# A change to a kernel

A Trainium2 kernel in raw Bass. Each change is traced through the code before it is run; then its result is given, and at the end why.

## The inputs

The reference program's inputs, by name, type and shape:

~~~text
L0_attn_x: float32 [8, 512, 128]
L0_attn_w_in: float32 [128, 128]
L0_attn_log_lambda: float32 [128]
L0_attn_w_out: float32 [128, 128]
L0_attn_D_skip: float32 [128]
L0_attn_ln1_g: float32 [128]
L0_attn_ln1_b: float32 [128]
L0_attn_ln2_g: float32 [128]
L0_attn_ln2_b: float32 [128]
L0_attn_w1: float32 [256, 128]
L0_attn_b1: float32 [256]
L0_attn_w2: float32 [128, 256]
L0_attn_b2: float32 [128]
L0_ffn_router_w: float32 [8, 128]
L0_ffn_w1: float32 [8, 256, 128]
L0_ffn_w2: float32 [8, 128, 256]
L1_attn_Wq: float32 [128, 128]
L1_attn_Wk: float32 [128, 128]
L1_attn_Wv: float32 [128, 128]
L1_attn_Wo: float32 [128, 128]
L1_ffn_gate_w: float32 [128, 8]
L1_ffn_bias: float32 [8]
L1_ffn_up_w: float32 [8, 128, 512]
L1_ffn_up_b: float32 [8, 512]
L1_ffn_down_w: float32 [8, 512, 128]
L1_ffn_down_b: float32 [8, 128]
L1_ffn_sw_up: float32 [128, 512]
L1_ffn_sb_up: float32 [512]
L1_ffn_sw_down: float32 [512, 128]
L1_ffn_sb_down: float32 [128]
~~~

## The kernel

This version passes the check below. Parts that the changes do not touch are left out, as marked.

~~~python
import concourse.bass as bass
from concourse import mybir
from contextlib import ExitStack
F32 = mybir.dt.float32
F32R = mybir.dt.float32r
BF16 = mybir.dt.bfloat16
I32 = mybir.dt.int32
ALU = mybir.AluOpType
ACT = mybir.ActivationFunctionType
AX = mybir.AxisListType
P = 128
B, T = 8, 512
TB = T // P
# ... lines 14 to 17 left out
H, DH = 16, 8
HG = 4
# ... lines 20 to 22 left out
G = H // HG
SLAB = P // HG
# ... lines 25 to 39 left out
def setup(nc, s, A, sem, sb):
# ... lines 41 to 59 left out
    with nc.Block() as block:
# ... lines 61 to 85 left out
        def _(pool):
# ... lines 87 to 90 left out
            pool.memset(s.before[:, :], 1.0).then_inc(cst, 1)
# ... lines 92 to 94 left out
            pool.affine_select(out=s.before[:, :], in_=s.before[:, :], compare_op=ALU.is_gt, fill=0.0, base=0,
# ... lines 96 to 115 left out
            selv = sel[:, :, :].rearrange("p r (g c) -> p r g c", g=HG)
            pool.memset(selv[:, 0, :, DH:2 * DH], -1.0).then_inc(cst2, 1)
            pool.memset(selv[:, 1, :, 2 * DH:3 * DH], -1.0).then_inc(cst2, 1)
            pool.memset(selv[:, 1, :, 3 * DH:3 * DH + 2], 1.0).then_inc(cst2, 1)
            pool.memset(selv[:, 2, :, 3 * DH:3 * DH + 2], 1.0).then_inc(cst2, 1)
        @block.scalar
        def _(act):
            act.wait_ge(evac_v, 2)
            act.activation(lamc[:, 0:1], s.vec[:, LAM:LAM + 1], ACT.Sigmoid).then_inc(lam_in, 1)
            for g in range(0, len(jobs), 2):
# ... lines 126 to 128 left out
                if g == HEADS:
                    turned_in = turned_in.rearrange("p (k h d) -> p k h d", k=2, d=DH)
                act.copy(jobs[g][1], turned_in).then_inc(evac_a, 1)
        @block.vector
        def _(dve):
# ... lines 134 to 156 left out
            chained(dve.tensor_scalar(s.lam[:, :], s.lam[:, :], lamc[:, 0:1], None, ALU.mult))
            chained(dve.tensor_scalar(lamc[:, 1:2], lamc[:, 0:1], -1.0, 1.0, ALU.mult, ALU.add))
            dve.tensor_scalar(win[:, :], nat[:, 0, :], lamc[:, 1:2], None, ALU.mult).then_inc(win_r, 1)
            dve.tensor_scalar(s.dskip[:, :], s.ident[:, :], s.vec[:, DSK:DSK + 1], None, ALU.mult).then_inc(chain, 1)
# ... lines 161 to 218 left out
def lru_block(nc, s, A, sem, sb):
    def pair(name, shape):
        return [sb(f"{name}{k}", shape) for k in range(2)]
    xin, u0, n1, n2, x1 = (pair(n, [P, TB, P]) for n in ("xin", "u0", "n1", "n2", "x1"))
    u1, y, h = (pair(n, [P, T]) for n in ("u1", "y", "h"))
    hm = pair("hm", [P, F0, T])
    st2, mv2 = pair("st2", [P, TB, 6]), pair("mv2", [P, TB, 2])
    zeros, zeros_ready = sb("zeros", [P, ZR * P]), sem("zeros_ready")
    mu, r0, r1, sd2 = (pair(n, [P, TB]) for n in ("mu", "r0", "r1", "sd2"))
    names = ("xin_ready", "cols_ready", "u0_ready", "n1_ready", "u_turned", "u1_ready", "up_ready", "y_ready", "x1_ps", "x1_ready",
             "st2_ready", "mv2_ready", "sd2_ready", "r2_ready", "n2_ready", "x1b_ready", "h_turned", "h_ready", "hid_ready",
             "hm_ready", "mlp_ready", "mlp_read", "x_done")
    q = {n: sem(n + "_l") for n in names}
    bank = lambda k: s.ps[:, 512 * k:512 * k + 512]
    psT, psU, psX, psO = ([bank(2 * n), bank(2 * n + 1)] for n in range(4))
    flat = lambda t: t[:, :, :].rearrange("p j d -> p (j d)")
    def line(eng, turn):
        turn(0, 0, False, True, True)
        with eng.Fori(0, (B - 4) // 2) as i:
            for k in (1, 2):
                turn(2 * i + k, k % 2, True, True, True)
        for t in range(B - 3, B + 1):
            turn(t, t % 2, True, t + 1 < B, t + 2 < B)
    with nc.Block() as block:
        @block.sync
        def _(sp):
            sp.wait_ge(zeros_ready, 1)
            for x in s.xslots:
                sp.dma_start(x.rearrange("(p a n) d -> p a (n d)", a=GS // ZR, n=ZR),
                             zeros[:, :].unsqueeze(1).broadcast_to([P, GS // ZR, ZR * P])).then_inc(s.zeroed, 16)
# ... lines 249 to 255 left out
        def _(dve):
            def first_norm(b, k):
                tiles = bass.ds(TB * b, TB)
                for col, source in ((mu[k][:, :], s.mv[:, tiles, 0]), (r0[k][:, :], s.rstd[:, tiles]), (r1[k][:, :], s.rr[:, tiles])):
                    dve.tensor_copy(col, source).then_inc(q["cols_ready"], 1)
                dve.wait_ge(q["cols_ready"], 3 * b + 3)
                dve.wait_ge(q["xin_ready"], b + 1)
                for j in range(TB):
                    w = dve.tensor_scalar(n1[k][:, j, :], xin[k][:, j, :], mu[k][:, j:j + 1], r1[k][:, j:j + 1],
                                          ALU.subtract, ALU.mult)
                w.then_inc(q["n1_ready"], 1)
            def recurrence(b, k):
                dve.wait_ge(q["up_ready"], b + 1)
                dve.tensor_tensor_scan(y[k][:, :], s.lam[:, :], psU[k], 0.0, ALU.mult, ALU.add).then_inc(q["y_ready"], 1)
# ... lines 270 to 281 left out
            def second_norm(b, k):
# ... lines 283 to 285 left out
                for j in range(TB):
                    w = dve.tensor_scalar(n2[k][:, j, :], x1[k][:, j, :], mv2[k][:, j, 0:1], sd2[k][:, j:j + 1],
                                          ALU.subtract, ALU.mult)
                w.then_inc(q["n2_ready"], 1)
            def finish(b, k):
# ... lines 291 to 295 left out
                dve.tensor_tensor(out, out, x1[k][:, :, :], ALU.add).then_inc(q["x_done"], 1)
                wait_apart(dve, q["x_done"], b + 1)
                batch_stats(dve, s, b, 1)
            def turn(t, k, before, after, later):
                here = not (isinstance(t, int) and t == B)
                if here:
                    residual(t, k)
                if later:
                    first_norm(t + 2, k)
                if here:
                    second_norm(t, k)
                if after:
                    recurrence(t + 1, 1 - k)
                if before:
                    finish(t - 1, 1 - k)
# ... lines 311 to 315 left out
            line(dve, turn)
        @block.gpsimd
        def _(pool):
            def norm(b, k):
                wait_apart(pool, q["cols_ready"], 3 * b + 3)
                wait_apart(pool, q["xin_ready"], b + 1)
                for j in range(TB):
                    w = pool.tensor_scalar(u0[k][:, j, :], xin[k][:, j, :], mu[k][:, j:j + 1], r0[k][:, j:j + 1],
                                           ALU.subtract, ALU.mult)
                w.then_inc(q["u0_ready"], 1)
            def turn(t, k, before, after, later):
                if not (isinstance(t, int) and t == B):
                    pool.wait_ge(q["n2_ready"], t + 1)
                    pool.tensor_tensor(x1[k][:, :, :], x1[k][:, :, :], s.b2row[:, :, :], ALU.add).then_inc(q["x1b_ready"], 1)
                if later:
                    norm(t + 2, k)
# ... lines 332 to 334 left out
            line(pool, turn)
        @block.scalar
        def _(act):
# ... lines 338 to 343 left out
            def turn(t, k, before, after, later):
                if before:
                    act.wait_ge(q["h_turned"], t)
                    act.activation(h[1 - k][:, :], psT[1 - k], ACT.Identity, bias=s.vec[:, B2V:B2V + 1],
                                   scale=s.vec[:, G2:G2 + 1]).then_inc(q["h_ready"], 1)
                if later:
                    act.wait_ge(q["u0_ready"], t + 1)
                    load(t + 2, k)
                if before:
                    act.wait_ge(q["hid_ready"], t)
                    for c, ps in enumerate((psU[1 - k], psX[1 - k])):
                        w = act.activation(hm[1 - k][:, c, :], ps, ACT.Relu, bias=s.vec[:, HB + c:HB + c + 1])
                    w.then_inc(q["hm_ready"], 1)
                if not (isinstance(t, int) and t == B):
                    act.wait_ge(q["mv2_ready"], t + 1)
                    act.activation(sd2[k][:, :], mv2[k][:, :, 1], ACT.Sqrt, bias=s.eps1[:, :]).then_inc(q["sd2_ready"], 1)
                if after:
                    input_(t + 1, 1 - k)
# ... lines 362 to 365 left out
            line(act, turn)
        @block.tensor
        def _(pe):
# ... lines 369 to 376 left out
            def turn(t, k, before, after, later):
                here = not (isinstance(t, int) and t == B)
                if here:
                    pe.wait_ge(q["y_ready"], t + 1)
                    for j in range(TB):
                        o = psX[k][:, j * P:j * P + P]
                        pe.matmul(o, y[k][:, j * P:j * P + P], s.m1T[:, 0:P], start=True, stop=False)
                        w = pe.matmul(o, u1[k][:, j * P:j * P + P], s.dskip[:, :], start=False, stop=True)
                    w.then_inc(q["x1_ps"], 1)
                if before:
                    pe.wait_ge(q["h_ready"], t)
                    pe.wait_ge(q["x1_ready"], t)
                    for c, ps in enumerate((psU[1 - k], psX[1 - k])):
                        w = pe.matmul(ps, s.m1T[:, P + c * P:2 * P + c * P], h[1 - k][:, :], start=True, stop=True)
                    w.then_inc(q["hid_ready"], 1)
                if after:
                    turn_rows(n1, 1 - k, q["n1_ready"], t + 2, q["u_turned"])
                if before:
                    pe.wait_ge(q["hm_ready"], t)
                    pe.wait_ge(q["mlp_read"], t)
                    for j in range(TB):
                        for c in range(F0):
                            w = pe.matmul(psO[1 - k][:, j * P:j * P + P], hm[1 - k][:, c, j * P:j * P + P],
                                          s.m2T[:, c * P:c * P + P], start=(c == 0), stop=(c == F0 - 1))
                    w.then_inc(q["mlp_ready"], 1)
                if after:
                    project(t + 1, 1 - k)
                if here:
                    turn_rows(n2, k, q["n2_ready"], t + 1, q["h_turned"])
            turn_rows(n1, 0, q["n1_ready"], 1, q["u_turned"])
            project(0, 0)
            line(pe, turn)
def normalise(dve, s, nb, mu, r, i, chain, count):
# ... lines 410 to 414 left out
    for j in range(TB):
        m = dve.tensor_scalar(nb[:, j, :], nb[:, j, :], mu[:, j:j + 1], r[:, j:j + 1], ALU.subtract, ALU.mult)
    return m
def route(nc, s, sem, layer):
# ... lines 419 to 428 left out
    with nc.Block() as block:
        @block.vector
        def _(dve):
# ... lines 432 to 455 left out
            rev = s.rev[:, :].unsqueeze(1).broadcast_to(wide)
            bc = lambda t: t.unsqueeze(2).broadcast_to(wide)
            if layer == 1:
                link(dve.tensor_tensor(s.L[:, :, :], s.L[:, :, :],
                                       s.bcast[:, 2 * P:2 * P + E].unsqueeze(1).broadcast_to(wide), ALU.add))
            for k, (top, hot) in enumerate(((s.top[:, 0, :], s.hot[:, 0, :, :]), (s.top[:, 1, :], s.hot[:, 1, :, :]))):
                link(dve.tensor_reduce(top, s.L[:, :, :], AX.X, ALU.max))
                link(dve.tensor_tensor(hot, s.L[:, :, :], bc(top), ALU.is_equal))
                link(dve.tensor_tensor(hot, hot, rev, ALU.mult))
                link(dve.tensor_reduce(s.gt[:, :], hot, AX.X, ALU.max))
                link(dve.tensor_tensor(hot, hot, bc(s.gt[:, :]), ALU.is_equal))
                if k == 0:
                    link(dve.scalar_tensor_tensor(s.L[:, :, :], hot, -BIG, s.L[:, :, :], ALU.mult, ALU.add))
# ... lines 469 to 471 left out
            if layer == 0:
# ... lines 473 to 476 left out
                link(dve.tensor_tensor(s.top[:, 1, :], s.top[:, 1, :], s.top[:, 0, :], ALU.mult))
            else:
# ... lines 479 to 483 left out
                link(dve.tensor_tensor(s.top[:, :, :], s.top[:, :, :], s.gt[:, :].unsqueeze(1).broadcast_to([P, 2, NT]), ALU.mult))
                for k in two:
                    link(dve.tensor_tensor(s.wg[:, k, :, :], s.hot[:, k, :, :], bc(s.top[:, k, :]), ALU.mult))
# ... lines 487 to 492 left out
            link(dve.tensor_tensor_scan(flatC, s.keep[:, 0:GE * GT], psC, 0.0, ALU.mult, ALU.add))
# ... lines 494 to 499 left out
            link(dve.tensor_tensor_scan(s.ends[:, :], s.keep[:, GE * GT:GE * GT + GE], s.tot[:, :], 0.0, ALU.mult, ALU.add))
            link(dve.tensor_tensor(s.tot[:, :], s.ends[:, :], s.tot[:, :], ALU.subtract))
            link(dve.tensor_scalar(s.tot[:, :], s.tot[:, :], float(P), None, ALU.mult))
            link(dve.tensor_tensor(C, C, s.tot[:, :].unsqueeze(2).broadcast_to([P, GE, GT]), ALU.add))
            pos = C.rearrange("p (g e) j -> p g j e", g=NG)
            for k in two:
                hot = by_group(s.hot[:, k, :, :])
                link(dve.tensor_tensor(hot, hot, pos, ALU.mult))
                link(dve.tensor_reduce(s.gt[:, :], s.hot[:, k, :, :], AX.X, ALU.add))
                link(dve.tensor_copy(s.slot[:, k, :], s.gt[:, :]))
            for g in range(NG):
                cmp = s.cmp[0:1, :, :]
                link(dve.tensor_tensor(cmp, s.tileno[0:1, :].unsqueeze(2).broadcast_to([1, GS, E]),
                                       s.ends[0:1, E * g:E * g + E].unsqueeze(1).broadcast_to([1, GS, E]), ALU.is_ge))
# ... lines 514 to 532 left out
        def _(pool):
            pool.sem_inc(xf_done, 2)
            if layer == 1:
                pool.memset(s.gate9[:, :, :], 1.0)
                with pool.Fori(0, B // 2) as i:
                    for k in two:
                        pool.wait_ge(xs_ready, 2 * i + (k + 1))
                        pool.tensor_copy(s.xf[:, bass.ds(T * (2 * i + k), T)], xs[k][:, :]).then_inc(xf_done, 1)
                pool.wait_ge(xf_done, B + 2)
        @block.tensor
        def _(pe):
            def turn(b, k):
                pe.wait_ge(nb_ready, b + 1)
                for j in range(TB):
                    m = pe.transpose(psT[k][:, j * P:j * P + P], nb[k][:, j, :], s.ident[:, :])
                m.then_inc(turned, 1)
# ... lines 549 to 555 left out
            turn(0, 0)
            with pe.Fori(0, B // 2 - 1) as i:
                for k in two:
                    turn(2 * i + (k + 1), 1 - k)
                    logits(2 * i + k, k)
            turn(B - 1, 1)
# ... lines 562 to 565 left out
            pe.matmul(psR, s.before[:, :], Mb, start=True, stop=True)
# ... lines 567 to 581 left out
def combine(dve, s, sums, b, x_done=None):
# ... lines 583 to 589 left out
    gates = s.top[:, :, TB * b:TB * b + TB].rearrange("p k t -> p t k").unsqueeze(3).broadcast_to([P, TB, 2, P])
    link(dve.tensor_tensor(rows, rows, gates, ALU.mult))
# ... lines 592 to 595 left out
    if sums.layer == 1:
        link(dve.tensor_tensor(acc, acc, s.SH[:, TB * b:TB * b + TB, :], ALU.add))
        link(dve.tensor_reduce(s.mu[0][:, :], acc, AX.X, ALU.max, apply_absolute_value=True))
        link(dve.tensor_scalar(s.mu[0][:, :], s.mu[0][:, :], 0.1, 1e-6, ALU.mult, ALU.add))
        link(dve.reciprocal(s.mu[0][:, :], s.mu[0][:, :]))
        link(dve.tensor_scalar(s.mu[0][:, :], s.mu[0][:, :], 0.1, None, ALU.mult))
        link(dve.tensor_tensor(acc, acc, s.mu[0][:, :].unsqueeze(2).broadcast_to([P, TB, P]), ALU.mult))
        dve.tensor_tensor(xs, xs, acc, ALU.add).then_inc(x_done, 1)
        dve.wait_ge(x_done, b + 1)
# ... lines 605 to 607 left out
def experts(nc, s, sem, layer, out=None):
# ... lines 609 to 622 left out
    x_done = None
    if layer == 1:
        gb_ready, gT_ps, gT_ready, sh_ready, sg_done, sy_ready, sy_read, x_done, x_out = (
            sem(n + tag) for n in ("gb_ready", "gT_ps", "gT_ready", "sh_ready", "sg_done", "sy_ready", "sy_read", "x_done", "x_out"))
    NC = F0 if layer == 0 else F1
    bank = lambda k: s.ps[:, 512 * k:512 * k + 512]
# ... lines 629 to 637 left out
    if layer == 0:
        w_turned, w_even, w_odd = (sem(n) for n in ("w_turned", "w_even", "w_odd"))
        for half, W in enumerate((s.w1T[:, :, :].rearrange("p e (c d) -> p (e c) d", c=F0), s.w2T[:, :, :])):
            for c in range(0, E * F0, 4):
                jobs.append(([s.stage[:, E * F0 * half + c + k, :] for k in range(4)],
# ... lines 643 to 645 left out
    with nc.Block() as block:
        @block.sync
        def _(sp):
# ... lines 649 to 677 left out
            if layer == 1:
                for b in range(B):
                    sp.wait_ge(x_done, b + 1)
# ... lines 681 to 739 left out
        def _(dve):
# ... lines 741 to 775 left out
            for i in range(BODIES - LOOSE, BODIES):
# ... lines 777 to 779 left out
                if layer == 1 or i < BODIES - 1:
                    combine(dve, s, sums, i - BODIES + LOOSE, x_done)
            if layer == 1:
                for b in range(GD, B):
# ... lines 784 to 786 left out
                    combine(dve, s, sums, b, x_done)
        @block.tensor
        def _(pe):
# ... lines 790 to 810 left out
            def shared_first(b, c):
                pe.wait_ge(sg_done, NC * b + (c + 1))
                pe.matmul(psH[c % 2], s.swup[:, c * P:c * P + P], s.xf[:, T * b:T * b + T], start=True, stop=True).then_inc(sh_ready, 1)
# ... lines 814 to 834 left out
            def turn(i, r):
                pe.wait_ge(x_load[r], 16 * i + (loaded + 16))
                for j in range(TB):
                    m = pe.transpose(psT[r][:, j * P:j * P + P], xt[r][:, j, :], s.ident[:, :])
                m.then_inc(x_turned, 1)
            def first(i, t):
# ... lines 841 to 860 left out
            def body(i, more):
                for t in range(BT):
                    if t == TB - 1 and more:
                        turn(i + 1, 0)
                    if t == BT - 2 and more:
                        turn(i + 1, 1)
                    if t + 2 < BT:
                        first(i, t + 2)
                    elif more:
                        first(i + 1, t + 2 - BT)
# ... lines 871 to 874 left out
            turn(0, 0)
            turn(0, 1)
            first(0, 0)
            first(0, 1)
# ... lines 879 to 884 left out
def attention(nc, s, sem, sb):
    NCH = 5 * HG // 2
    names = ("nb_ready", "turned", "xs_ready", "p_ps", "high_ready", "p_ready", "v_ps", "v_ready", "vz_ready", "s_ready",
             "s_read", "m_ready", "mh_ready", "mc_ready", "mt_ps", "q2_ready", "w_ready", "e_ready", "cut", "pv_ready", "o_ready", "ot_ps",
             "rd_ready", "a_ready", "at_ps", "af_ready", "wo_ps", "x_done", "slabs", "vz_zero", "ln_in")
    q = {n: sem(n + "_t") for n in names}
    qk_in = [sem(f"qk_in{g}") for g in range(G)]
    kept = [sem(f"kept{k}") for k in range(2)]
    terms = [nc.dram_tensor(f"terms{k}", (B, 3 * P, T), F32, kind="Internal").ap() for k in range(2)]
    Q, KZ = sb("Q", [P, G, T], F32R), sb("KZ", [P, H, T], F32R)
    high, low = [[sb(f"{n}{k}", [P, T], F32R) for k in range(2)] for n in ("high", "low")]
    Vs = sb("Vs", [P, TB, P])
    Vz = sb("Vz", [P, TB, H, SLAB])
    Q2 = [sb(f"Q2{k}", [P, T], F32R) for k in range(2)]
    Mc, identr = sb("Mc", [P, TB, P], F32R), sb("identr", [P, P], F32R)
    Pb = sb("Pb", [P, 2 * NCH, T])
    m = sb("m", [P, H, TB + 2])
    OT, AF, AT = sb("OT", [P, T]), s.xs[1], s.nb[1]
    st_ready, mv_ready, std_ready, done = s.stats_sems
    nb, xs = s.nb[0], s.xs[0]
    bank = lambda k: s.ps[:, 512 * k:512 * k + 512]
    MISC, PV = bank(7), bank(6)
    KEY, QUERY = 0, 1
    WRITES, READS = 16 * 3, 16 * 2 * HG
    units = [((3, 0), (3, 1)), ((3, 2), (3, 3)), ((2, 0), (2, 1)), ((0, 0), (2, 2)), ((1, 0), (1, 1))]
    NU, TWO_TILES = len(units), 3
    chunks = [[(g, 0, 0)] for g in range(HG)] + [[(g, 3, 0), (g, 1, P)] for g in range(HG)]
    chunks += [[(0, 2, 0), (1, 2, 2 * P)], [(2, 2, 0), (3, 2, 2 * P)]]
    where = {(g, kt): (c, col) for c, ch in enumerate(chunks) for g, kt, col in ch}
    slab = lambda g: slice(SLAB * g, SLAB * g + SLAB)
    with nc.Block() as block:
        @block.sync
        def _(sp):
            def keep(b):
                for k, parts in ((KEY, (high, high, low)), (QUERY, (high, low, high))):
                    wait_apart(sp, q["p_ready"], 2 * b + (k + 1))
                    for t, part in enumerate(parts):
                        sp.dma_start(terms[k][bass.ds(b, 1), P * t:P * t + P, :].rearrange("b p t -> (b p) t"),
                                     part[k][:, :].bitcast(F32)).then_inc(kept[k], 16)
            def spread(b, gg, used):
                if gg == 0:
                    for k in (KEY, QUERY):
                        wait_apart(sp, kept[k], WRITES * b + WRITES)
                if used is not None:
                    wait_apart(sp, q["w_ready"], used)
                for g in range(HG):
# ... lines 931 to 937 stand in the diff
                spread(0, gg, None)
            with sp.Fori(0, B - 1) as b:
                keep(b + 1)
                for gg in range(G):
                    spread(b + 1, gg, NCH * G * b + NCH * (gg + 1))
            for gg in range(G):
                sp.wait_ge(qk_in[gg], READS * B)
        @block.gpsimd
        def _(pool):
            def norm_in(b, used):
                wait_apart(pool, q["turned"], used)
                tiles = bass.ds(TB * b, TB)
                pool.tensor_copy(s.mu[0][:, :], s.mv[:, tiles, 0]).then_inc(q["ln_in"], 1)
                pool.tensor_copy(s.r[0][:, :], s.rstd[:, tiles]).then_inc(q["ln_in"], 1)
                pool.tensor_copy(nb[:, :, :], s.X[:, tiles, :]).then_inc(q["ln_in"], 1)
                wait_apart(pool, q["ln_in"], 3 * b + 1)
            def norm_rows(first, end):
                for j in range(first, end):
                    w = pool.tensor_scalar(nb[:, j, :], nb[:, j, :], s.mu[0][:, j:j + 1], s.r[0][:, j:j + 1],
                                           ALU.subtract, ALU.mult)
                if end == TB:
                    w.then_inc(q["nb_ready"], 1)
            def spread(b, used):
# ... lines 961 to 967 stand in the diff
                if part < 2:
                    v = Pb[:, c:c + 4, 0:P * (part + 1)].rearrange("p c (t k) -> p c t k", k=P)
                else:
                    v = Pb[:, c:c + 2, :].rearrange("p c (t k) -> p c t k", k=2 * P)[:, :, :, 0:P]
                pool.affine_select(out=v, in_=v, compare_op=ALU.is_ge, fill=0.0, base=0,
                                   pattern=[[0, 2 if part == 2 else 4], [0, 2 if part else 1], [1, P]], channel_multiplier=-1)\
                    .then_inc(q["cut"], 1)
            def body(b, last, ahead):
                for gg in range(G):
                    n = G * b + gg
                    if gg == 0:
                        spread(b, G * b)
                    cut(n, gg, 0)
                    cut(n, gg, 1)
                    cut(n, gg, 2)
                    if ahead and gg == 1:
                        norm_in(b + 2, b + 2)
                        norm_rows(0, 2)
                    if ahead and gg == 2:
# ... lines 987 to 994 stand in the diff
            spread(0, None)
            for b in range(B // 2, B):
                gather(pool, s, s.sums, b)
                if b == B // 2 + 1:
                    norm_in(2, 2)
                    norm_rows(0, TB)
            pool.wait_ge(done, STDS[3])
            with pool.Fori(1, B - 2) as b:
                body(b, False, True)
            body(B - 2, False, False)
            body(B - 1, True, False)
        @block.vector
        def _(dve):
            dve.sem_inc(q["s_read"], 2)
            dve.tensor_copy(Q[:, :, :].rearrange("p G (t c) -> p (G t) c", c=P),
                            s.zero[:, :].unsqueeze(1).broadcast_to([P, G * TB, P])).then_inc(q["slabs"], 1)
            dve.tensor_copy(KZ[:, :, :].rearrange("p h (t c) -> p (h t) c", c=P),
                            s.zero[:, :].unsqueeze(1).broadcast_to([P, H * TB, P])).then_inc(q["slabs"], 1)
            dve.wait_ge(q["slabs"], 2)
            for g in range(HG):
                rows = slab(g)
                dve.tensor_scalar(KZ[rows, g:H:HG, :].rearrange("p h (t c) -> p h t c", c=P),
                                  s.zero[rows, :].unsqueeze(1).unsqueeze(1).broadcast_to([SLAB, G, TB, P]), s.sgn[rows, 2:3], None, ALU.add)\
                   .then_inc(q["slabs"], 1)
            dve.tensor_copy(identr[:, :], s.ident[:, :])
            dve.tensor_copy(Mc[:, :, :], s.zero[:, :].unsqueeze(1).broadcast_to([P, TB, P])).then_inc(q["slabs"], 1)
# ... lines 1021 to 1023 left out
            def lower(b, k, ps):
                dve.wait_ge(q["high_ready"], 2 * b + (k + 1))
                dve.scalar_tensor_tensor(low[k][:, :], high[k][:, :].bitcast(F32), -1.0, ps, ALU.mult, ALU.add)\
                   .then_inc(q["p_ready"], 1)
            def maxima(n, gg, u):
                dve.wait_ge(q["s_ready"], NU * n + (u + 1))
                odd = (NU * gg + u) % 2
                ps = s.ps[:, 1024 * odd:1024 * odd + 1024]
                top = m[:, HG * gg:HG * gg + HG, :]
                if u == TWO_TILES:
                    tops = top[:, :, 0:3:2].rearrange("p g t -> p t g")
                    w = dve.tensor_reduce(tops, ps.rearrange("p (t g k) -> p t g k", t=2, g=HG), AX.X, ALU.max)
                else:
                    w = dve.tensor_reduce(top[:, :, (TB + 1, 3, TB, None, 1)[u]],
                                          ps.rearrange("p (t g k) -> p g t k", t=2, g=HG), AX.XY, ALU.max)
                w.then_inc(q["s_read"], 1)
            def negate(n, gg):
                dve.wait_ge(q["s_read"], NU * n + (NU + 2))
                top = m[:, HG * gg:HG * gg + HG, :]
                dve.tensor_tensor(top[:, :, 2:4], top[:, :, 2:4], top[:, :, 4:6], ALU.max).then_inc(q["m_ready"], 1)
                dve.wait_ge(q["m_ready"], n + 1)
                mg = top[:, :, 0:TB].rearrange("p h t -> p t h")
                rows = Mc[:, :, :].rearrange("p t (g c) -> p t g c", g=HG)
                hi, lo = rows[:, :, :, 3 * DH], rows[:, :, :, 3 * DH + 1]
                dve.tensor_scalar(hi, mg, -1.0, None, ALU.mult).then_inc(q["mh_ready"], 1)
                dve.wait_ge(q["mh_ready"], n + 1)
                dve.scalar_tensor_tensor(lo, mg, -1.0, hi.bitcast(F32), ALU.mult, ALU.subtract).then_inc(q["mc_ready"], 1)
# ... lines 1051 to 1063 stand in the diff
                out = s.X[:, bass.ds(TB * b, TB), :]
                dve.tensor_tensor(out, out, MISC.rearrange("p (j d) -> p j d", j=TB), ALU.add).then_inc(q["x_done"], 1)
            def next_stats(b):
                wait_apart(dve, q["x_done"], b + 1)
                batch_stats(dve, s, b, 3)
            def body(b, first, last):
                more = not last
                for gg in range(G):
                    n = G * b + gg
                    n1, n2 = gg + 1 < G or more, gg + 2 < G or more
                    g1, g2 = (gg + 1) % G, (gg + 2) % G
                    if n1:
                        maxima(n + 1, g1, 3)
                    if gg == 0 and more:
                        lower(b + 1, KEY, MISC)
                    if gg == 2 and not first:
                        finish(b - 1)
                    if n1:
                        maxima(n + 1, g1, 4)
                        negate(n + 1, g1)
                    if n2:
                        maxima(n + 2, g2, 0)
                    if gg == 0 and more:
                        lower(b + 1, QUERY, MISC)
                    if n2:
                        maxima(n + 2, g2, 1)
                    if n1:
# ... lines 1091 to 1098 stand in the diff
                    elif gg == 3:
                        next_stats(b - 1)
                if first:
                    dve.wait_ge(std_ready, STDS[3])
                    dve.reciprocal(s.rstd[:, EARLY:NT], s.std[:, EARLY:NT]).then_inc(done, 1)
            lower(0, KEY, MISC)
            lower(0, QUERY, PV)
            for u in range(NU):
                maxima(0, 0, u)
            negate(0, 0)
            maxima(1, 1, 0)
            shift(0, 0)
            maxima(1, 1, 1)
            maxima(1, 1, 2)
            body(0, True, False)
# ... lines 1114 to 1120 stand in the diff
        def _(act):
            act.sem_inc(q["e_ready"], 2)
            scale_roots(act, s, 2)
            def to_xs(b):
                act.wait_ge(q["turned"], b + 1)
                act.activation(xs[:, :], MISC, ACT.Identity).then_inc(q["xs_ready"], 1)
            def upper(b, k, ps):
                act.wait_ge(q["p_ps"], 2 * b + (k + 1))
                if not (isinstance(b, int) and b == 0):
                    act.wait_ge(kept[k], WRITES * b)
                act.activation(high[k][:, :], ps, ACT.Identity).then_inc(q["high_ready"], 1)
            def values(b):
                act.wait_ge(q["v_ps"], b + 1)
                act.activation(Vs[:, :, :].rearrange("p j d -> p (j d)"), MISC, ACT.Identity).then_inc(q["v_ready"], 1)
            def exps(n, gg, first, end):
                for c in range(first, end):
                    act.wait_ge(q["w_ready"], NCH * n + (c + 1))
                    if c == 0 and not (isinstance(n, int) and n < 2):
                        act.wait_ge(q["pv_ready"], n - 1)
                    act.activation(Pb[:, NCH * (gg % 2) + c, :], bank(4 + c % 2), ACT.Exp, bias=s.low[:, :], scale=DH ** -0.5)\
                       .then_inc(q["e_ready"], 1)
            def sums(n):
                act.wait_ge(q["pv_ready"], n + 1)
                act.activation(OT[:, :], PV, ACT.Identity).then_inc(q["o_ready"], 1)
            def to_af(b):
                act.wait_ge(q["at_ps"], b + 1)
                act.activation(AF[:, :], MISC, ACT.Identity).then_inc(q["af_ready"], 1)
            def body(b, first, last, ahead):
                for gg in range(G):
                    n = G * b + gg
                    exps(n, gg, 0, 2)
                    if gg == 0 and not last:
                        upper(b + 1, KEY, MISC)
                    if gg == 1 and not first:
                        to_af(b - 1)
# ... lines 1156 to 1162 stand in the diff
                        upper(b + 1, QUERY, MISC)
                    if gg == 3 and ahead:
                        to_xs(b + 2)
                    exps(n, gg, 6, NCH)
            to_xs(0)
            upper(0, KEY, MISC)
            upper(0, QUERY, PV)
            values(0)
            to_xs(1)
            body(0, True, False, True)
            act.wait_ge(mv_ready, 2 * B * 3)
            act.activation(s.std[:, EARLY:NT], s.mv[:, EARLY:NT, 1], ACT.Sqrt, bias=s.eps1[:, :]).then_inc(std_ready, 1)
            with act.Fori(1, B - 2) as b:
                warm(act, s, b + (NG * GS // (2 * TB) - 1), ACT.Exp)
                body(b, False, False, True)
# ... lines 1178 to 1180 left out
            sums(G * B - 1)
            to_af(B - 1)
        @block.tensor
        def _(pe):
            def turn_in(b):
                pe.wait_ge(q["nb_ready"], b + 1)
                for j in range(TB):
                    w = pe.transpose(MISC[:, j * P:j * P + P], nb[:, j, :], s.ident[:, :])
# ... lines 1189 to 1192 left out
            def values_in(b):
                for j in range(TB):
                    w = pe.matmul(MISC[:, j * P:j * P + P], xs[:, j * P:j * P + P], s.m2T[:, 2 * P:3 * P], start=True, stop=True)
                w.then_inc(q["v_ps"], 1)
            def row_scores(n, gg, u, b):
                if u == 0:
                    pe.wait_ge(qk_in[gg], READS * b + READS)
                pe.wait_ge(q["s_read"], NU * n + (u + 1))
                for k, (qt, kt) in enumerate(units[u]):
                    ps = bank(2 * ((NU * gg + u) % 2) + k).rearrange("p (g k) -> p g k", g=HG)
                    last = pe.matmul(ps, Q[:, gg, qt * P:qt * P + P], KZ[:, HG * gg:HG * gg + HG, kt * P:kt * P + P],
                                     start=True, stop=qt != kt)
                    if qt == kt:
                        last = pe.matmul(ps, s.identb[:, :], s.later[:, :].unsqueeze(1).broadcast_to([P, HG, P]),
                                         start=False, stop=True)
                last.then_inc(q["s_ready"], 1)
            def shift(n):
                pe.wait_ge(q["mc_ready"], n + 1)
                for t in range(TB):
                    w = pe.matmul(MISC[:, t * P:t * P + P], Mc[:, t, :], identr[:, :], start=True, stop=True)
                w.then_inc(q["mt_ps"], 1)
            def weights(n, gg, first, end, masked):
                if first == 0:
                    pe.wait_ge(q["q2_ready"], n + 1)
                for c in range(first, end):
                    pe.wait_ge(q["e_ready"], NCH * n + (c + 1))
                    ps = bank(4 + c % 2)
                    for g, kt, col in chunks[c]:
                        w = pe.matmul(ps[:, col:col + T - kt * P], KZ[:, HG * gg + g, kt * P:kt * P + P],
                                      Q2[gg % 2][:, kt * P:T], start=True, stop=not masked)
                        if masked:
                            w = pe.matmul(ps[:, col:col + P], s.identb[:, :], s.laterT[:, :], start=False, stop=True)
# ... lines 1225 to 1231 stand in the diff
                    pe.wait_ge(q["cut"], 3 * n + ({0: 1, 1: 2, 3: 2, 2: 3}[kt] - 3 * G))
# ... lines 1233 to 1248 stand in the diff
            def output(b):
                pe.wait_ge(q["af_ready"], b + 1)
                for j in range(TB):
                    w = pe.matmul(MISC[:, j * P:j * P + P], AF[:, j * P:j * P + P], s.m2T[:, 3 * P:4 * P], start=True, stop=True)
                w.then_inc(q["wo_ps"], 1)
            def body(b, first, last, ahead):
                more = not last
                for gg in range(G):
                    n = G * b + gg
                    n1, n2 = gg + 1 < G or more, gg + 2 < G or more
                    g1, g2 = (gg + 1) % G, (gg + 2) % G
                    b1, b2 = b + (gg + 1) // G, b + (gg + 2) // G
                    before = gg > 0 or not first
                    weights(n, gg, 0, 2, first)
                    if n1:
                        row_scores(n + 1, g1, 4, b1)
                    weights(n, gg, 2, 3, first)
                    if before:
                        sums(n - 1, (gg - 1) % G, b - (gg == 0), 2, first)
                    weights(n, gg, 3, 5, first)
                    if n2:
                        row_scores(n + 2, g2, 0, b2)
                    weights(n, gg, 5, 6, first)
                    if gg == 0 and more:
                        pe.wait_ge(q["p_ready"], 2 * b + 3)
                        project(b + 1, QUERY, MISC)
# ... lines 1275 to 1282 stand in the diff
                        row_scores(n + 2, g2, 1, b2)
                    weights(n, gg, 7, 8, first)
                    if n2:
                        row_scores(n + 2, g2, 2, b2)
                    weights(n, gg, 8, 9, first)
                    if n1:
                        if gg == 0 and more:
# ... lines 1290 to 1297 stand in the diff
                            pe.wait_ge(q["xs_ready"], b + 3)
# ... lines 1299 to 1323 stand in the diff
            project(0, QUERY, PV)
            pe.wait_ge(q["p_ready"], 1)
            values_in(0)
            pe.wait_ge(q["v_ready"], 1)
            turn_in(1)
            for u in range(NU):
                row_scores(0, 0, u, 0)
            row_scores(1, 1, 0, 0)
            pe.wait_ge(q["xs_ready"], 2)
            shift(0)
            for u in range(1, 4):
                row_scores(1, 1, u, 0)
            pe.wait_ge(q["q2_ready"], 1)
            project(1, KEY, MISC)
            body(0, True, False, True)
            with pe.Fori(1, B - 2) as b:
                body(b, False, False, True)
# ... lines 1341 to 1348 stand in the diff
    with ExitStack() as ctx:
        def allocator(stack):
            return lambda name, shape, dt=F32: stack.enter_context(nc.sbuf_tensor(name, shape, dt))
        def sem(name):
            return ctx.enter_context(nc.semaphore(name))
        sb = allocator(ctx)
        wait_apart.pace = {e.engine: sem(f"pace_{n}") for n, e in
                     (("dve", nc.vector), ("sp", nc.sync), ("pool", nc.gpsimd))}
        def own_buffers(stage):
            with ExitStack() as own:
                stage(nc, s, sem, allocator(own))
        s = Shared()
        s.ps = ctx.enter_context(nc.psum_tensor("ps", [P, 8 * 512], F32))
        s.X = sb("X", [P, NT, P])
        s.x_in = sem("x_in")
# ... lines 1364 to 1368 left out
        s.bcast, s.sgn, s.lam = sb("bcast", [P, 2 * P + E]), sb("sgn", [P, 3]), sb("lam", [P, T])
        s.dskip, s.winT, s.m1T, s.m2T = sb("dskip", [P, P]), sb("winT", [P, P]), sb("m1T", [P, 3 * P]), sb("m2T", [P, 4 * P])
        s.zero = sb("zero", [P, P])
        s.before, s.onesb = sb("before", [P, P], BF16), sb("onesb", [P, P], BF16)
        s.keep, s.tileno = sb("keep", [P, NG * E * GT + NG * E]), sb("tileno", [1, GS])
        s.xslots, s.yslots = ([nc.dram_tensor(f"{n}slots{g}", (GS * P, P), F32, kind="Internal").ap() for g in range(NG)]
                              for n in "xy")
        s.zeroed, s.w0_in, s.w1_in = sem("slots_zeroed"), sem("w0_in"), sem("w1_in")
        s.x_load, s.w_load = [sem(f"x_load{r}") for r in range(2)], [sem(f"w_load{t}") for t in range(2 * TB)]
        s.stats_sems = [sem(f"stats_{n}") for n in ("st", "mv", "std", "done")]
        s.warmed = sem("warmed")
        s.route_sems = [sem(f"route_{n}") for n in ("exp_in", "exp_ready", "mb_ready", "rank_ps")]
        s.qkT = sb("qkT", [P, 2, P])
        s.down9 = sb("down9", [E + 1, P])
        s.up, s.down = sb("up", [P, E, F1 * P]), sb("down", [P, E * F1, P])
        s.swup, s.swdn = sb("swup", [P, F1 * P]), sb("swdn", [P, F1, P])
# ... lines 1385 to 1391 stand in the diff
            with ExitStack() as own:
                fs = allocator(own)
                s.XN = fs(f"XN{layer}", [P, NT, P])
                if layer == 1:
                    s.xf = fs("xf", [P, B * T])
                    s.SH = fs("SH", [P, NT, P])
                    s.hs = [fs(f"hs{k}", [P, F1, T]) for k in range(2)]
                    s.wg = fs("wg", [P, 2, NT, E])
                s.L, s.hot = fs(f"L{layer}", [P, NT, E]), fs(f"hot{layer}", [P, 2, NT, E])
                s.gt = fs(f"gt{layer}", [P, NT])
                s.gate9, s.gb = fs(f"gate9{layer}", [P, NT, E + 1]), fs(f"gb{layer}", [P, TB, E + 1])
                s.gT, s.te = fs(f"gT{layer}", [E + 1, T]), fs(f"te{layer}", [1, NG * GS], I32)
                s.tef, s.cmp = fs(f"tef{layer}", [1, NG * GS]), fs(f"cmp{layer}", [1, GS, E])
                s.Mb = fs(f"Mb{layer}", [P, NG, E, GT], BF16)
                s.C, s.tot, s.ends = fs(f"C{layer}", [P, NG * E, GT]), fs(f"tot{layer}", [P, NG * E]), fs(f"ends{layer}", [P, NG * E])
# ... lines 1407 to 1409 left out
                s.xT = [fs(f"xT{layer}{k}", [P, T]) for k in range(2)]
# ... lines 1411 to 1443 left out
~~~

## The check

Each version is built for the chip and then run in the instruction-level simulator with its race detector on. The run must end, and the outputs must be finite and agree with the reference within bounds. A version can fail by a data race, a semaphore race, a deadlock, NaN or inf, wrong values, a read of memory that it has not written, or a refusal by the build. The simulator fills memory that was never written with NaN and refuses most reads of bytes that still belong to an earlier tile.

## Change 1, to the kernel above

~~~diff
--- before.py
+++ after.py
@@ -931,7 +931,7 @@
                     rows = slice(SLAB * g, SLAB * g + 3 * DH)
                     for k, dst in ((QUERY, Q[rows, gg, :]), (KEY, KZ[rows, HG * gg + g, :])):
                         heads = terms[k][bass.ds(b, 1), :, :].rearrange("b (r h) t -> h (b r) t", h=H)
-                        sp.dma_start(dst.bitcast(F32), heads[HG * gg + g, :, :]).then_inc(qk_in[gg], 16)
+                        sp.dma_start(dst.bitcast(F32), heads[G * g + gg, :, :]).then_inc(qk_in[gg], 16)
             sp.wait_ge(q["slabs"], 7)
             keep(0)
             for gg in range(G):
@@ -961,7 +961,11 @@
                 wait_apart(pool, q["v_ready"], b + 1)
                 if used is not None:
                     wait_apart(pool, q["pv_ready"], used)
-                pool.tensor_copy(Vz[:, :, :, 0:DH], Vs[:, :, :].rearrange("p j (h d) -> p j h d", d=DH)).then_inc(q["vz_ready"], 1)
+                for odd in range(2):
+                    to = Vz[:, :, :, :].rearrange("p j (a l g) c -> p j a l g c", l=2, g=HG)[:, :, :, odd, :, 2 * DH * odd:2 * DH * odd + DH]
+                    frm = Vs[:, :, :].rearrange("p j (g a l d) -> p j a l g d", a=2, l=2, d=DH)[:, :, :, odd, :, :]
+                    for a in range(2):
+                        pool.tensor_copy(to[:, :, a, :, :], frm[:, :, a, :, :]).then_inc(q["vz_ready"], 1)
             def cut(n, gg, part):
                 wait_apart(pool, q["e_ready"], NCH * n + (6, 10, 12)[part])
                 c = NCH * (gg % 2) + 4 * part
@@ -987,8 +991,10 @@
                         norm_rows(2, TB)
             pool.memset(Vz[:, :, :, :], 0.0).then_inc(q["vz_zero"], 1)
             pool.wait_ge(q["vz_zero"], 1)
-            pool.memset(Vz[:, :, :, DH:DH + 1], 1.0).then_inc(q["vz_zero"], 1)
-            pool.wait_ge(q["vz_zero"], 2)
+            for odd in range(2):
+                ones = Vz[:, :, :, :].rearrange("p j (a l g) c -> p (j a) l g c", l=2, g=HG)[:, :, odd, :, (2 * odd + 1) * DH:(2 * odd + 1) * DH + 1]
+                pool.memset(ones, 1.0).then_inc(q["vz_zero"], 1)
+            pool.wait_ge(q["vz_zero"], 3)
             pool.wait_ge(done, STDS[2] + 1)
             norm_in(1, 1)
             norm_rows(0, TB)
@@ -1051,13 +1057,13 @@
             def shift(n, gg):
                 dve.wait_ge(q["mt_ps"], n + 1)
                 dve.tensor_tensor(Q2[gg % 2][:, :], MISC, Q[:, gg, :].bitcast(F32), ALU.add).then_inc(q["q2_ready"], 1)
-            def divide(n, gg):
-                dve.wait_ge(q["ot_ps"], n + 1)
-                v = MISC.rearrange("p (t g c) -> p t g c", t=TB, g=HG)
+            def divide(pair, half):
+                dve.wait_ge(q["ot_ps"], pair + 1)
+                v = MISC.rearrange("p (t l c) -> p t l c", l=2, c=2 * DH)
                 dve.reciprocal(s.rd[:, :, :], v[:, :, :, DH]).then_inc(q["rd_ready"], 1)
-                dve.wait_ge(q["rd_ready"], n + 1)
-                dst = AT[:, :, HG * DH * gg:HG * DH * gg + HG * DH].rearrange("p t (g d) -> p t g d", d=DH)
-                dve.tensor_tensor(dst, v[:, :, :, 0:DH], s.rd[:, :, :].unsqueeze(3).broadcast_to([P, TB, HG, DH]), ALU.mult)\
+                dve.wait_ge(q["rd_ready"], pair + 1)
+                dst = AT[:, :, :].rearrange("p t (g a l d) -> p (t g) a l d", g=HG, a=2, l=2)[:, :, half, :, :]
+                dve.tensor_tensor(dst, v[:, :, :, 0:DH], s.rd[:, :, :].unsqueeze(3).broadcast_to([P, TB * HG, 2, DH]), ALU.mult)\
                    .then_inc(q["a_ready"], 1)
             def finish(b):
                 dve.wait_ge(q["wo_ps"], b + 1)
@@ -1091,8 +1097,10 @@
                         shift(n + 1, g1)
                     if n2:
                         maxima(n + 2, g2, 2)
-                    if gg > 0 or not first:
-                        divide(n - 1, (gg - 1) % G)
+                    if gg == 2:
+                        divide(2 * b, 0)
+                    elif gg == 0 and not first:
+                        divide(2 * b - 1, 1)
                     if first:
                         for late in {0: [3], 1: [4], 2: [5, 6], 3: [7]}[gg]:
                             combine(dve, s, s.sums, late)
@@ -1114,7 +1122,7 @@
             with dve.Fori(1, B - 1) as b:
                 body(b, False, False)
             body(B - 1, False, True)
-            divide(G * B - 1, G - 1)
+            divide(2 * B - 1, 1)
             finish(B - 1)
             next_stats(B - 1)
         @block.scalar
@@ -1156,7 +1164,7 @@
                     if gg == 3 and not last:
                         values(b + 1)
                     exps(n, gg, 2, 3)
-                    if gg > 0 or not first:
+                    if gg == 2 or (gg == 0 and not first):
                         sums(n - 1)
                     exps(n, gg, 3, 6)
                     if gg == 0 and not last:
@@ -1225,7 +1233,7 @@
                     w.then_inc(q["w_ready"], 1)
             def sums(n, gg, b, kt, masked):
                 if kt == 0:
-                    pe.wait_ge(q["vz_ready"], b + 1)
+                    pe.wait_ge(q["vz_ready"], 4 * b + 4)
                 if masked:
                     pe.wait_ge(q["e_ready"], NCH * n + {0: 6, 1: 10, 3: 10, 2: 12}[kt])
                 else:
@@ -1233,16 +1241,17 @@
                 for g in range(HG):
                     c, col = where[g, kt]
                     w = pe.matmul(PV[slab(g), kt * P:T], Vz[:, kt, HG * gg + g, :],
-                                  Pb[:, NCH * (gg % 2) + c, col:col + T - kt * P], start=(kt == 0), stop=(kt == 2))
+                                  Pb[:, NCH * (gg % 2) + c, col:col + T - kt * P],
+                                  start=(kt == 0 and gg % 2 == 0), stop=(kt == 2 and gg % 2 == 1))
                 if kt == 2:
                     w.then_inc(q["pv_ready"], 1)
-            def turn(n):
-                pe.wait_ge(q["o_ready"], n + 1)
+            def turn(pair):
+                pe.wait_ge(q["o_ready"], pair + 1)
                 for t in range(TB):
                     w = pe.transpose(MISC[:, t * P:t * P + P], OT[:, t * P:t * P + P], s.ident[:, :])
                 w.then_inc(q["ot_ps"], 1)
             def turn_out(b):
-                pe.wait_ge(q["a_ready"], G * b + G)
+                pe.wait_ge(q["a_ready"], 2 * b + 2)
                 for t in range(TB):
                     w = pe.transpose(MISC[:, t * P:t * P + P], AT[:, t, :], s.ident[:, :])
                 w.then_inc(q["at_ps"], 1)
@@ -1275,8 +1284,10 @@
                     if gg == 3 and ahead:
                         pe.wait_ge(q["v_ready"], b + 2)
                         turn_in(b + 2)
-                    if before:
-                        pe.wait_ge(q["o_ready"], n)
+                    if gg == 2:
+                        pe.wait_ge(q["o_ready"], 2 * b + 1)
+                    elif gg == 0 and before:
+                        pe.wait_ge(q["o_ready"], 2 * b)
                     sums(n, gg, b, 0, first)
                     weights(n, gg, 6, 7, first)
                     if n2:
@@ -1290,8 +1301,6 @@
                             pe.wait_ge(q["p_ready"], 2 * b + 4)
                         elif gg == 1 and not first:
                             pe.wait_ge(q["af_ready"], b)
-                        elif gg == 1:
-                            pe.wait_ge(q["q2_ready"], n + 1)
                         elif gg == 2 and not first:
                             pe.wait_ge(q["x_done"], b)
                         elif gg == 3 and ahead:
@@ -1299,25 +1308,26 @@
                         elif gg == 3:
                             pe.wait_ge(q["v_ready"], b + 2)
                         else:
-                            pe.wait_ge(q["a_ready"], n - 1)
+                            pe.wait_ge(q["q2_ready"], n + 1)
                         shift(n + 1)
                     weights(n, gg, 9, NCH, first)
                     sums(n, gg, b, 1, first)
-                    if before:
-                        pe.wait_ge(*((q["q2_ready"], n + 2) if n1 else (q["a_ready"], n - 1)))
-                        turn(n - 1)
+                    if gg == 2 or (gg == 0 and before):
+                        pe.wait_ge(q["q2_ready"], n + 2)
+                        turn(2 * b if gg == 2 else 2 * b - 1)
                     sums(n, gg, b, 3, first)
                     if n2:
                         row_scores(n + 2, g2, 3, b2)
-                    if gg < 2:
-                        if not first:
-                            pe.wait_ge(q["a_ready"], n)
-                            (turn_out if gg == 0 else output)(b - 1)
+                    if gg == 0 and not first:
+                        turn_out(b - 1)
+                    elif gg == 1 and not first:
+                        pe.wait_ge(q["q2_ready"], n + 2)
+                        output(b - 1)
                     elif gg == 2 and more:
-                        pe.wait_ge(q["a_ready"], n)
+                        pe.wait_ge(q["a_ready"], 2 * b + 1)
                         values_in(b + 1)
                     elif gg == 3 and ahead:
-                        pe.wait_ge(q["a_ready"], n)
+                        pe.wait_ge(q["q2_ready"], n + 2)
                         project(b + 2, KEY, MISC)
             turn_in(0)
             project(0, KEY, MISC)
@@ -1341,8 +1351,8 @@
             body(B - 2, False, False, False)
             body(B - 1, False, True, False)
             sums(G * B - 1, G - 1, B - 1, 2, False)
-            pe.wait_ge(q["a_ready"], G * B - 1)
-            turn(G * B - 1)
+            pe.wait_ge(q["a_ready"], 2 * B - 1)
+            turn(2 * B - 1)
             turn_out(B - 1)
             output(B - 1)
 def build(nc, A, out):
@@ -1385,7 +1395,7 @@
         s.st, s.mvt, s.mv = sb("st", [P, TB, 6]), sb("mvt", [P, TB, 2]), sb("mv", [P, NT, 2])
         s.std, s.std2, s.rstd, s.rr = (sb(n, [P, NT]) for n in ("std", "std2", "rstd", "rr"))
         s.mu, s.r = [sb(f"muc{k}", [P, TB]) for k in range(2)], [sb(f"rc{k}", [P, TB]) for k in range(2)]
-        s.rd = sb("rd", [P, TB, HG])
+        s.rd = sb("rd", [P, TB * HG, 2])
         s.nb, s.xs = [sb(f"nb{k}", [P, TB, P]) for k in range(2)], [sb(f"xs{k}", [P, T]) for k in range(2)]
         s.b2row = s.bcast[:, 0:P].unsqueeze(1).broadcast_to([P, TB, P])
         def ffn(layer):
~~~

### Trace

1. Hunks in order.
   - sp.spread: the DRAM row set for slab g, pass gg becomes head `G * g + gg`.
   - pool.spread: one copy Vs→Vz becomes four, so `vz_ready` rises by 4 per batch.
   - pool start: ones go to column 8 for even passes and 24 for odd; the `vz_zero` target becomes 3.
   - dve.divide: works per pair of passes, with new views of MISC, `s.rd` and AT.
   - dve body and tail: fewer divides.
   - act body: `sums` runs only at gg 2 and 0.
   - pe.sums: waits `vz_ready` at 4b+4; start/stop span two passes in PV (bank 6).
   - pe.turn, turn_out, body and tail: `o_ready`, `a_ready` and `ot_ps` count pairs; the MISC (bank 7) waits change.
   - build: `s.rd` becomes [P, 16, 2].

2. Head numbering. H=16, G=HG=4. `heads` indexes h from `"b (r h) t"`, and the old V copy used `(h d)` with the same h, so h is the natural head. Head 4g+gg now sits in slab g of pass gg. In V, `"p j (g a l d)"` gives feature 32g+16a+8l+d, which is head 4g+2a+l, and it lands at Vz index 8a+4l+g = 4·gg+g with gg=2a+l. That is the index `HG * gg + g` read by `sums`. In the output, `"p t (g a l d)"` at `half` gives head 4g+2·half+l. All three agree. KZ and m are indexed by position (gg, g), and the DMA fills that position with the same head.

3. Vz contents. Even passes have V in columns 0:8 and 1.0 in column 8; odd passes have V in 16:24 and 1.0 in column (2·1+1)·8=24. The rest stays 0 from `memset(Vz[:, :, :, :], 0.0)`. Could a core run ahead of the zeroing? `pool.wait_ge(q["vz_zero"], 1)` stands between, and the total after both ones-memsets is 1+2=3, the value waited for. The four copies write disjoint columns from the ones and from each other. Each operand has three free dims: `to` steps 512, 32, 1 and `frm` 128, 32, 1. The merge `(j a)` holds, since 2·256=512. Everything is SBUF, legal for GpSimd.

4. `vz_ready`. Batch 0 ends at 4, batch 1 at 8, batch 7 at 32; PE waits 4, 8, 32, so all four copies are in. The overwrite of Vz for batch b waits `pv_ready` G·b, and that increment still fires every pass at kt==2. Vs is overwritten by values(b+1), behind `v_ps`, whose PE producer follows the vz wait of batch b. That closes.

5. PV accumulation. PE order for passes 0 and 1 is kt 0, 1, 3 of pass 0, kt 2 of pass 0 (in the gg 1 body), then kt 0, 1, 3 of pass 1, and kt 2 in the gg 2 body. Does a start clear live sums? `start=(kt == 0 and gg % 2 == 0)` fires once per quadrant per pair, on all 512 columns `PV[slab(g), 0:T]`. The Trainium skill's PSUM page says that a first matmul clears the bank by written quadrants only; slab g is exactly one quadrant, so the four slabs do not disturb each other. Later matmuls find bits set and add. An odd pass adds 0 into partitions 0:16 of the slab and an even pass 0 into 16:32, so the halves stay separate. Pb is the exp output with cuts to zero, finite as before.

6. PV handover. Act `sums(n-1)` at gg 2 waits `pv_ready` n, i.e. pass gg 1 complete; `o_ready` becomes 2b+1. PE waits `o_ready` 2b+1 before kt 0 of gg 2. At gg 0 of batch b it waits 2b, the count after pair 2b-1. Odd passes need no wait, because nobody reads PV between. Total: 1 in batch 0, 2 in each of seven batches, 1 in the tail =16; the final `turn(2 * B - 1)` waits 16. OT for the next pair is written after a `pv_ready` of PE work issued behind the previous `turn`, and the TensorE page says matmuls complete in program order.

7. MISC in a middle batch, b=3 (n=12..15).
   - gg 0: `p_ready` 9, project QUERY, `p_ready` 10, shift(13), `q2_ready` 14, turn(5), then turn_out(2) waits `a_ready` 6. divide(5,1) makes `a_ready` 6 after reading MISC.
   - gg 1: `af_ready` 3 (Act has read turn_out), shift(14), `q2_ready` 15, output(2).
   - gg 2: `x_done` 3 (finish read MISC), shift(15), `q2_ready` 16, turn(6), `a_ready` 7, values_in(4).
   - gg 3: `v_ready` 5, turn_in(5), `xs_ready` 6, shift(16), `q2_ready` 17, project(5, KEY).
   
   Each overwrite has a wait on the last reader.

8. MISC in batch 0. gg 0 does shift(1) with no turn. gg 1 falls into `else`, `q2_ready` n+1 = 2, which is DVE's shift(1). gg 2 also falls into `else`: `q2_ready` 3 covers shift(2). Then shift(3), wait 4, turn(0), `a_ready` 1, values_in(1). gg 3: `v_ready` 2. The removed `elif gg == 1` is covered by the new `else`.

9. MISC in the last batches. For b=6, gg 3 takes `v_ready` 8, then shift(28) with no project after. For b=7, gg 0 has more False, so `else` waits `q2_ready` 29, the reader of shift(28). Then shift(29), wait 30, turn(13), turn_out(6) at `a_ready` 14. gg 2: shift(31), wait 32, turn(14). gg 3 writes no MISC. The tail waits `a_ready` 15, then turn(15), and turn_out waits 16 from the tail `divide(2 * B - 1, 1)`. Counts match: `ot_ps` reaches 16.

10. divide shapes. MISC row = 128t+32g+16l+c, and `(t l c)` with l=2, c=16 gives t=16. `v[:, :, :, DH]` is columns 8 and 24 of each slab, the two ones-sums. `rd` [P,16,2], v [P,16,2,8] and dst [P,16,2,8] agree, and `(t g)` merges as 4·32=128. There is one PSUM input. The reciprocal to multiply dependency waits `rd_ready` pair+1. The next pair's reciprocal waits for a turn that follows `a_ready`, so rd is not overwritten early. AT is rewritten only after an `ot_ps` issued behind turn_out.

11. Could the longer stalls deadlock? At gg 0 PE holds in turn_out for DVE's divide, which follows maxima(n+2, 2). That needs row_scores u=2, issued earlier on PE. turn needs `o_ready` from act sums, which sits before exps 3..6 and needs only the kt 2 matmuls already issued. Act's to_af in gg 1 waits for `at_ps`, which this turn_out provides. At gg 1 `q2_ready` n+2 comes from DVE shift(n+1), whose shift matmuls were issued just above. row_scores u=3 needs maxima u=1, before any divide. No cycle appears.

12. Other places. Whether hidden parts of combine also touch `s.rd` or AT's buffer is not printed; the size of `rd` is the same 32 words, and divides now run less often and no earlier. Q/KZ DMA counts per `qk_in[gg]` are unchanged.

13. Forecast. Nothing found rises above a suspicion. The riskiest new access is the odd pass accumulating into PV without a wait; `start=(kt == 0 and gg % 2 == 0)` together with the `o_ready` 2b+1 and 2b waits closes it. The MISC waits re-derived in steps 7 to 9 close as well. The version is expected to pass.

Verdict before the run: it passes the check (chance of passing: 91 in 100).

### Result

The version passed the check. It also gave the right result on a Trainium2 chip.

## Why change 1 passed

A near version failed with a data race:

~~~text
PsumBankConflict: PSUM bank conflict (core 0): PE WRITE(ps) and the earlier DVE READ(ps) both use PSUM bank 7, partitions 0-31, and nothing orders them: the earlier instruction is DVE instruction #997 and engine PE is only synchronized with DVE instructions through #995.
Prior Instruction I-4328 : DVE TensorTensor wait:S[rd_ready_t]>=15 out=[dt.float32@nb1_set:[[512, 128], [32, 16], [1, 16]]] in=[dt.float32@ps_set+3584:[[4096, 128], [16, 32], [1, 8]], dt.float32@rd_set:[[32, 128], [1, 32], [0, 8]]] op=AluOpType.mult  update:S[a_ready_t]++1
[cut]
~~~

From that version to this one:

~~~diff
--- before.py
+++ after.py
@@ -1352,5 +1352,5 @@
             body(B - 1, False, True, False)
             sums(G * B - 1, G - 1, B - 1, 2, False)
-            pe.wait_ge(q["x_done"], B - 1)
+            pe.wait_ge(q["a_ready"], 2 * B - 1)
             turn(2 * B - 1)
             turn_out(B - 1)
~~~

The easiest place to break is bank 7, `MISC`, at the end. With `divide` run per pair, `divide(14, 0)` in batch 7 reads `MISC`, and gg 3 of that batch writes nothing there. The next writer is the tail's `turn(2 * B - 1)`.

`pe.wait_ge(q["a_ready"], 2 * B - 1)` waits for 15, the increment attached to the multiply of pair 14, so the last reader has finished.

The near version waited for `x_done` 7 instead. In the vector `body`, `finish(b - 1)` at gg 2, which gives that 7, comes before `divide(2 * b, 0)`, so the count can be met while the divide still reads.

The message names that divide: `rd_ready_t` >= 15 is pair 14, `ps_set+3584` is bank 7 (7 × 512), and the update is `a_ready_t`. PE was ordered only through #995, two before #997. That is likely the `shift(31)` add, covered by the earlier `q2_ready` 32 wait; the message does not name it. The PE write is likely the tail's transposes: `turn`'s own `o_ready` wait orders it with Act, not with this divide.

The rule comes from the message and the Trainium skill's PSUM page: two engines may not access one bank and quadrant at once, so a wait must stand between them. The unchanged kernel had `a_ready` at `G * B - 1` there.

The trace in hindsight. Step 9 decided it: "The tail waits `a_ready` 15, then turn(15)" is exactly the line the near version lacked. The final step ranked the `PV` accumulation as riskiest, but the near version shows a break in `MISC`; steps 7 to 9 had covered that too.

Step 12 is false in "the size of `rd` is the same 32 words": `[P, TB, HG]` held 4 × 4 = 16 words per partition, and `[P, TB * HG, 2]` holds 16 × 2 = 32. The outcome does not depend on it.

Step 12 also left open whether left-out parts of `combine` touch `s.rd` or the buffer of `AT`. The passing run, race detector on, reported no such race, and the chip gave the right result.

To carry over. When a per-pass read of a shared PSUM bank becomes per-pair, recount, for each later write into that bank including the tail's, which semaphore value the last reader itself increments. A count from an instruction issued before that reader does not order the write.
